# A change to a kernel

A Trainium2 kernel in raw Bass. Each change is traced through the code before it is run; then its result is given, and at the end why.

## The inputs

The reference program's inputs, by name, type and shape:

~~~text
L0_attn_X: float32 [2, 2048, 512]
L0_attn_ln_g: float32 [512]
L0_attn_ln_b: float32 [512]
L0_attn_Wq: float32 [512, 512]
L0_attn_bq: float32 [512]
L0_attn_Wk: float32 [512, 512]
L0_attn_bk: float32 [512]
L0_attn_Wv: float32 [512, 512]
L0_attn_bv: float32 [512]
L0_attn_Wo: float32 [512, 512]
L0_attn_bo: float32 [512]
L0_ffn_gate_up_packed: int32 [2816, 64]
L0_ffn_gate_up_scales: float16 [4, 2816]
L0_ffn_down_packed: int32 [512, 176]
L0_ffn_down_scales: float16 [11, 512]
~~~

## The kernel

This version passes the check below. Parts that the changes do not touch are left out, as marked.

~~~python
import concourse.bass as bass
import concourse.mybir as mybir
F32 = mybir.dt.float32
F32R = mybir.dt.float32r
F16 = mybir.dt.float16
BF16 = mybir.dt.bfloat16
I32 = mybir.dt.int32
U16 = mybir.dt.uint16
ALU = mybir.AluOpType
ACT = mybir.ActivationFunctionType
AX = mybir.AxisListType
B, S, D, H, DH = 2, 2048, 512, 16, 32
T = B * S
I = 1408
IC = I // 128
KC = D // 128
NT = T // 512
SC = float(1.0 / (32.0 ** 0.5))
NEG = -1.0e30
XS = 256.0
BASE = 16512
C0 = 7936
WD0 = C0 + 45056
A0 = C0 + 90112
X0 = A0 + 45056
H0 = X0 + 32768
XB0 = H0 + 20480
XR0 = XB0 + 8192
QS0 = A0
KP0 = C0 + 65536
LAG = 9
NE = 4
class Signal:
    def __init__(self, nc, name, step=1):
        self.sem, self.step, self.n, self.turn = nc.alloc_semaphore(name), step, 0, {}
    def up(self, key=None):
        self.n += self.step
        if key is not None:
            self.turn[key] = self.n
        return self.sem, self.step
    def at(self, key):
        return self.sem, self.turn.get(key, 0)
    def now(self):
        return self.sem, self.n
    def mark(self, key):
        self.turn[key] = self.n
class Ring:
    def __init__(self, banks):
        self.banks, self.took, self.place = banks, [], {}
    def take(self, key):
        if key not in self.place:
            self.place[key] = len(self.took)
            self.took.append(key)
        n = self.place[key]
        return self.banks[n % len(self.banks)], self.took[n - len(self.banks)] if n >= len(self.banks) else None
    def of(self, key):
        return self.banks[self.place[key] % len(self.banks)]
class Eng:
    def __init__(self, e):
        self.e, self.seen = e, {}
    def wait_ge(self, sem, value):
        if self.e is not None:
            assert value > 0, sem.name
            if self.seen.get(sem.name, 0) < value:
                self.seen[sem.name] = value
                self.e.wait_ge(sem, value)
    def then_inc(self, sem, value):
        return self
    def matmul(self, *a, **k):
        return self.e.matmul(*a, **k) if self.e else self
    def transpose(self, *a, **k):
        return self.e.transpose(*a, **k) if self.e else self
    def activation(self, *a, **k):
        return self.e.activation(*a, **k) if self.e else self
    def tensor_tensor(self, *a, **k):
        return self.e.tensor_tensor(*a, **k) if self.e else self
    def tensor_scalar(self, *a, **k):
        return self.e.tensor_scalar(*a, **k) if self.e else self
    def scalar_tensor_tensor(self, *a, **k):
        return self.e.scalar_tensor_tensor(*a, **k) if self.e else self
    def tensor_copy(self, *a, **k):
        return self.e.tensor_copy(*a, **k) if self.e else self
    def reduce_max(self, *a, **k):
        return self.e.reduce_max(*a, **k) if self.e else self
    def reciprocal(self, *a, **k):
        return self.e.reciprocal(*a, **k) if self.e else self
    def bn_stats(self, *a, **k):
        return self.e.bn_stats(*a, **k) if self.e else self
    def bn_aggr(self, *a, **k):
        return self.e.bn_aggr(*a, **k) if self.e else self
    def memset(self, *a, **k):
        return self.e.memset(*a, **k) if self.e else self
    def affine_select(self, *a, **k):
        return self.e.affine_select(*a, **k) if self.e else self
    def block_transpose(self, *a):
        return self.e.transpose(*a) if self.e else self
    def dma_start(self, *a, **k):
        return self.e.dma_start(*a, **k) if self.e else self
class Prog:
    def __init__(self, nc, a):
        self.nc, self.a, self.nuid = nc, a, 0
        self.xa = nc.dram_tensor("xa", [T, D], F32).ap()
        self.xc = nc.dram_tensor("xc", [T, D], F32).ap()
        self.dg = nc.dram_tensor("dg", [IC, 128, 1024], F16).ap()
        self.dd = nc.dram_tensor("dd", [IC, 128, 2 * D], F32).ap()
        self.dk = nc.dram_tensor("dk", [32, 4 * S], F16).ap()
        bank = [nc.alloc_psum_tensor(f"ps{i}", [128, 512], F32) for i in range(2)]
        pair = [nc.alloc_psum_tensor(f"pp{i}", [128, 2, 512], F32) for i in range(3)]
        self.b = [bank[0][:, :], bank[1][:, :]] + [pair[i][:, n, :] for i in range(3) for n in range(2)]
        self.signals = []
        self.constants()
# ... lines 112 to 118 left out
        self.out = Out(self)
    def at(self, shape, dt, off):
        self.nuid += 1
        return self.nc.alloc_sbuf_tensor_at(f"sb{self.nuid}", list(shape), dt, offset=BASE + off)
    def sign(self, name, step=1):
        s = Signal(self.nc, name, step)
        self.signals.append(s)
        return s
    def constants(self):
        o = 0
        def take(shape, dt, size):
            nonlocal o
            t = self.at(shape, dt, o)
            o += (size + 31) // 32 * 32
            return t
# ... lines 134 to 138 left out
        self.ones = take([128, 32], F32, 128)
# ... lines 140 to 146 left out
        self.bias = take([128, 4, 4], F32, 64)
        self.bvb = take([128, 512], F32, 2048)
        self.bob = take([128, 512], F32, 2048)
        self.sg = take([128, 22, 4], F32, 352)
        self.sd = take([128, 4, 11], F32, 176)
        self.junk = take([128, 512], BF16, 1024)
        assert o <= C0
    def ffn_memory(self):
        self.wg = self.at([128, IC, KC, 2, 128], F16, C0 + 22528)
        self.wd = self.at([128, IC, 2, D], F32R, WD0)
        self.x1 = [self.at([128, KC, 512], F16, X0 + 8192 * i) for i in range(2)]
        self.x2 = [self.at([128, KC, 512], F16, X0 + 8192 * i + 4096) for i in range(2)]
        self.acc = [[self.at([128, 512], F32, A0 + 6144 * u + 2048 * i) for i in range(3)] for u in range(2)]
        self.tmp = [self.at([128, 512], F32, A0 + 12288 + 2048 * i) for i in range(2)]
        self.ysb = [self.at([128, 512], F32, A0 + 16384 + 2048 * i) for i in range(4)]
        self.h1 = [self.at([128, 512], F32R, H0 + 2048 * i) for i in range(3)]
        self.h2 = [self.at([128, 512], F32R, H0 + 6144 + 2048 * i) for i in range(3)]
        self.sil = [self.at([128, 512], F32, H0 + 12288 + 2048 * i) for i in range(2)]
        self.h = [self.at([128, 512], F32, H0 + 16384 + 2048 * i) for i in range(2)]
        self.xb = [self.at([128, 512], F32, XB0 + 2048 * i) for i in range(4)]
        self.xr = [self.at([128, 512], F32, XR0 + 2048 * i) for i in range(4)]
        self.marks = self.at([32, 4, 512], F16, H0)
        self.rows = self.at([16, 128], F32, XR0 + 7168)
        o = X0 + 16384
        self.pk = self.at([128, IC, 192], I32, o)
        self.vv = self.at([128, 4, 768], U16, o + 8448)
        self.w32 = [self.at([128, 4, 128], F32, XR0 + 2048 * i) for i in range(2)]
        self.t1 = [self.at([128, 384], U16, XR0 + 4096 + 1536 * i) for i in range(2)]
        self.sc16 = self.at([11, 2816 + 512], F16, A0 + 24576 + 13312)
        self.sc32 = self.at([11, 2816 + 512], F32, A0 + 24576)
    def attention_memory(self):
        self.qs = self.at([128, 4, 2, S], F16, QS0)
        self.ks = self.at([128, 4, 2, S], F16, C0)
        self.v = self.at([128, 16, D], F32, C0 + 32768)
        o = QS0 + 32768
        self.kp = [self.at([128, 4, S], F16, KP0), self.at([128, 4, S], F16, o)]
        self.qp = [self.at([128, 4, S], F16, o + 65536 - 49152 * i) for i in range(2)]
        self.avn = self.qs[:, :, :, :].rearrange("p g a s -> p g (a s)").bitcast(F32)
def rsqrt_dve(e, p, out, x, scale, eps, mult, w, done=None, key=None):
    V = p.V
    v, g, t = w[:, 0, :], w[:, 1, :], w[:, 2, :]
    e.wait_ge(*V.now())
    e.tensor_scalar(v, x, scale / mult ** 2, eps / mult ** 2, ALU.mult, ALU.add).then_inc(*V.up())
    yield
    e.wait_ge(*V.now())
    e.tensor_scalar(t.bitcast(I32), v.bitcast(I32), 1, None, ALU.logical_shift_right).then_inc(*V.up())
    yield
    e.wait_ge(*V.now())
# ... lines 195 to 207 left out
def norm_dve(e, p, ready, done, key, scale=1.0, eps=1e-5):
    V = p.V
    st, mv, rs, w = p.st, p.mv, p.rs, p.w4
    for tb in range(4):
# ... lines 212 to 219 left out
    for tb in range(4):
# ... lines 221 to 242 left out
        self.ring, self.Y = Ring(p.b[0:4]), p.b[4:8]
# ... lines 244 to 271 left out
        for tt in range(NT):
# ... lines 273 to 318 left out
    def norm_v(self, tt):
        return [("stat", tt, tb) for tb in range(4)] + [("isd", tt)] * 13
    def norm_a(self, tt):
        return [("apply", tt, tb) for tb in range(4)]
    def gated(self, n):
        return (self.last_h if n == NT * IC - 1 else self.h_made).at(n)
    def split(self, n):
        return (self.last_h2 if n == NT * IC - 1 else self.h2_made).at(n)
    def wide(self, m):
        return (self.scaled if m % 3 == 2 else self.widened).at(m)
    def final(self, tt):
        return self.ph == 1 and tt == NT - 1
    def finish_a(self, tt):
        return [("square", tt, tb) for tb in range(4)]
    def finish_v(self, tt):
        return [("rms", tt)] * 12
    def finish_y(self, tt):
        return [("last", tt, tb) for tb in range(4)]
    def slots(self, tt):
        out = {}
        def place(events, quarters, counts):
            events = list(events)
            for at, k in zip(quarters, counts):
                out.setdefault(at, []).extend(events[:k])
                events = events[k:]
            assert not events
        def v(*chunks):
            return [(i, c) for i in chunks for c in (0, 1)]
        def a(*chunks):
            return [(i, c) for i in chunks for c in (2, 3)]
# ... lines 349 to 361 left out
    def evacuated(self, tt, i, c, u):
        by = self.ev_act if c == 0 or (c == 1 and u == 1) else self.ev_dve
        return by.at((tt, i, c, u))
    def bank_free(self, key):
        what, *at = key
        if what == "group":
            return self.evacuated(*at)
        if what == "turn":
            return self.x2_made.at(tuple(at))
        i, part = divmod(at[0], 3)
        return self.w_kept.at(at[0]) if part < 2 else self.wl_kept.at(i)
    def acc_ready(self, n, c, u):
        tt, i = divmod(n, IC)
        if c == 2 and u == 1:
            return self.added.at(n)
        return self.evacuated(tt, i, c - 1, u) if not (c == 1 and u == 1) else self.ev_act.at((tt, i, 0, 1))
def ffn_pe(e, p, f):
    ring = f.ring
    for what, *at in f.plan:
# ... lines 381 to 428 left out
        elif what == "down":
# ... lines 430 to 436 left out
            if i == 0 and tt == 0:
                e.wait_ge(*(f.vec_kept.at(0) if f.deq else p.out.y_made.at((1, 15))))
            if f.deq:
                e.wait_ge(*f.wl_kept.at(i))
# ... lines 441 to 443 left out
            e.matmul(y, h1[:, c], p.wd[:, i, 1, :], start=False, stop=False)
            e.matmul(y, h2[:, c], p.wd[:, i, 0, :], start=False, stop=i == IC - 1).then_inc(*f.down_done.up((n, tb)))
def widen_act(e, p, f, m):
    i, part = divmod(m, 3)
    if part == 2:
        return
    o = 384 * (i % 2) + 128 * part
    e.wait_ge(p.V.sem, f.decoded.turn.get(i, 0))
    if m >= 2:
        e.wait_ge(*f.w_turned.at(m - 2))
    e.activation(p.w32[m % 2][:, :, :].rearrange("p g (q b) -> p g q b", b=4),
                 p.vv[:, :, o:o + 128].bitcast(F16).rearrange("p b (g q) -> p g q b", g=4), ACT.Copy,
                 scale=16384.0).then_inc(*f.widened.up(m))
def ffn_act(e, p, f, plan):
    for what, *at in plan:
        if what == "scales":
            e.wait_ge(*f.sc_in.at("all"))
            e.activation(p.sc32[0:4, 0:2816], p.sc16[0:4, 0:2816], ACT.Copy).then_inc(*f.sc_wide.up(0))
            e.activation(p.sc32[0:11, 2816:3328], p.sc16[0:11, 2816:3328], ACT.Copy, scale=16384.0).then_inc(
                *f.sc_wide.up(1))
            e.wait_ge(*f.sc_turned.at(0))
            e.activation(p.sg[:, :, :].rearrange("p a b -> p (a b)"), p.b[4][:, 0:88], ACT.Copy,
                         scale=1.0 / XS).then_inc(
                *f.sc_kept.up(0))
            e.wait_ge(*f.sc_turned.at(1))
            e.activation(p.sd[:, :, :].rearrange("p a b -> p (a b)"), p.b[5][:, 0:44], ACT.Copy).then_inc(
                *f.sc_kept.up(1))
        elif what == "turn":
            tt, c = at
            e.wait_ge(*f.turned.at((tt, c)))
            if tt >= 2 and c == 0:
                e.wait_ge(*f.gu_done.at((tt - 2, IC - 1, KC - 1, 1)))
            e.activation(p.x1[tt % 2][:, c, :], f.ring.of(("turn", tt, c)), ACT.Copy, scale=XS).then_inc(
                *f.x1_made.up((tt, c)))
        elif what == "scaled":
            widen_act(e, p, f, at[0])
        elif what == "weight":
# ... lines 481 to 483 left out
            if part < 2:
                e.activation(p.wg[:, IC - 1 - i, :, part, :], bank.rearrange("p (g o) -> p g o", g=4), ACT.Copy).then_inc(
                    *f.w_kept.up(at[0]))
            else:
                e.activation(p.wd[:, i, 0, :], bank, ACT.Copy).then_inc(*f.w_kept.up(at[0]))
            if at[0] + 2 < 3 * IC:
                widen_act(e, p, f, at[0] + 2)
# ... lines 491 to 586 left out
def ffn_dve(e, p, f, plan, gens):
    V = p.V
    for what, *at in plan:
# ... lines 590 to 606 left out
        elif what == "turn":
# ... lines 608 to 611 left out
            e.scalar_tensor_tensor(p.x2[tt % 2][:, c, :], f.ring.of(("turn", tt, c)), XS, p.x1[tt % 2][:, c, :],
                                   ALU.mult, ALU.subtract).then_inc(*f.x2_made.up((tt, c)))
        elif what == "weight":
            i, part = divmod(at[0], 3)
            if part == 2:
                e.wait_ge(*f.w_kept.at(at[0]))
                e.tensor_tensor(p.wd[:, i, 1, :], f.ring.of(("weight", at[0])), p.wd[:, i, 0, :],
                                ALU.subtract).then_inc(*f.wl_kept.up(i))
        elif what == "vectors":
            e.wait_ge(*f.vec_turned.at(0))
            e.tensor_copy(p.bias[:, :, :].rearrange("p a b -> p (a b)"), p.b[7][:, 0:16]).then_inc(*f.vec_kept.up(0))
            e.wait_ge(*f.vec_kept.now())
            e.tensor_scalar(p.bias[:, 2, :], p.bias[:, 2, :], SC, None, ALU.mult).then_inc(*f.vec_kept.up(1))
        elif what == "evac":
            tt, i, c, u = at
            n = tt * IC + i
            if c == 0 or (c == 1 and u == 1):
                continue
            a = p.acc[u][n % 3][:, :]
            e.wait_ge(*f.gu_done.at((tt, i, c, u)))
            if f.deq:
                e.wait_ge(*f.sc_kept.at(0))
            e.wait_ge(*f.acc_ready(n, c, u))
            e.scalar_tensor_tensor(a, f.ring.of(("group", *at)), p.sg[:, IC * u + i, c:c + 1], a, ALU.mult,
                                   ALU.add).then_inc(*f.ev_dve.up((tt, i, c, u)))
        elif what == "settle":
            if f.ph == 1:
                for q in range(4):
                    e.wait_ge(*p.out.stored[q].at((1, 3)))
        elif what == "silu":
# ... lines 642 to 644 left out
            elif n == NT * IC - 1:
                e.wait_ge(*f.silu_done.at(n))
                e.wait_ge(*f.ev_dve.at((NT - 1, IC - 1, 3, 1)))
                e.wait_ge(*f.h2_made.at(n - 2))
                e.tensor_tensor(p.h[n % 2][:, :], p.sil[n % 2][:, :], p.acc[1][n % 3][:, :], ALU.mult).then_inc(
                    *f.last_h.up(n))
        elif what == "h2" and at[0] == NT * IC - 1:
# ... lines 652 to 675 left out
def isd_dve(e, p, f, tt):
    yield from rsqrt_dve(e, p, p.rs[:, :], p.mv[:, :, 1], 1.0, 1e-5, 1.0, p.w4)
    e.wait_ge(*p.V.now())
    e.scalar_tensor_tensor(p.w4[:, 0, :], p.mv[:, :, 0], -1.0, p.rs[:, :], ALU.mult, ALU.mult).then_inc(*f.isd_made.up(tt))
    yield
def gate_dve(e, p, f, n):
    e.wait_ge(*f.silu_done.at(n))
    e.wait_ge(*f.ev_dve.at((n // IC, n % IC, 3, 1)))
    if n >= 2:
        e.wait_ge(*f.h2_made.at(n - 2))
    e.tensor_tensor(p.h[n % 2][:, :], p.sil[n % 2][:, :], p.acc[1][n % 3][:, :], ALU.mult).then_inc(*f.h_made.up(n))
def constants_pool(e, p):
    c = p.set_signals
    e.memset(p.idf[:, :], 0.0).then_inc(*c.up("i0"))
    e.memset(p.mS[:, :], 0.0).then_inc(*c.up("s0"))
    e.memset(p.mT[:, :], 0.0).then_inc(*c.up("t0"))
    e.memset(p.ones[:, :], 1.0).then_inc(*c.up())
    e.wait_ge(*c.at("i0"))
    e.affine_select(out=p.idf[:, :], in_=p.idf[:, :], compare_op=ALU.not_equal, fill=1.0, base=0,
                    pattern=[[-1, 128]], channel_multiplier=1).then_inc(*c.up("identity"))
    e.wait_ge(*c.at("s0"))
    e.affine_select(out=p.mS[:, :], in_=p.mS[:, :], compare_op=ALU.is_ge, fill=NEG, base=0,
                    pattern=[[-1, 128]], channel_multiplier=1).then_inc(*c.up())
# ... lines 699 to 705 left out
    for s in range(2):
        e.wait_ge(*c.now())
        e.affine_select(out=p.marks[:, :, :], in_=p.marks[:, :, :], compare_op=ALU.not_equal, fill=1.0,
                        base=-4 * s, pattern=[[-1, 4], [0, 512]], channel_multiplier=1).then_inc(*c.up("marks"))
def halves(f, n):
    if f.deq and n < IC:
        return (slice(0, 256), (n, "half")), (slice(256, 512), n)
    return (slice(0, 512), n),
def ffn_pool(e, p, f, plan):
    for what, *at in plan:
# ... lines 716 to 744 left out
        elif what == "silu":
            n = at[0]
            if not (f.deq and n < IC) and n < NT * IC - 1:
# ... lines 748 to 751 left out
                if n == IC:
                    e.wait_ge(*f.h_made.at(n - 1))
                e.tensor_tensor(p.h[n % 2][:, :], p.sil[n % 2][:, :], p.acc[1][n % 3][:, :], ALU.mult).then_inc(
                    *f.h_made.up(n))
        elif what == "last" and at[0] < NT - 1:
# ... lines 757 to 759 left out
            e.wait_ge(*f.res_in.at(tt))
            e.tensor_tensor(x, x, p.ysb[tb][:, :], ALU.add).then_inc(*f.x_out.up((tt, tb)))
        elif what == "h2" and at[0] < NT * IC - 1:
            n = at[0]
            e.wait_ge(*f.h1_made.at(n))
            if n >= 3:
                e.wait_ge(*f.down_done.at((n - 3, 3)))
            for x, key in halves(f, n):
                e.tensor_tensor(p.h2[n % 3][:, x], p.h[n % 2][:, x], p.h1[n % 3][:, x], ALU.subtract).then_inc(
                    *f.h2_made.up(key))
def weight_pieces(p, i):
    return ((p.wg[:, IC - 1 - i, :, :, :].rearrange("p a b c -> p (a b c)"), p.dg[i]),
            (p.wd[:, i, :, :].rearrange("p a b -> p (a b)").bitcast(F32), p.dd[i]))
def ffn_load_sp(e, p, f, tt):
    if tt >= 1:
        e.wait_ge(*f.turned.at((tt - 1, KC - 1)))
    if f.ph == 1:
        e.wait_ge(*p.out.stored[tt % 4].at((tt // 4, 3)))
    for tb in range(4):
        e.dma_start(p.xb[tb][:, :], f.src[tt, tb]).then_inc(*f.x_in.up(tt))
def first_sp(e, p, f):
    a = p.a
    ffn_load_sp(e, p, f, 0)
    e.dma_start(p.sc16[0:4, 0:2816], a["L0_ffn_gate_up_scales"]).then_inc(*f.sc_in.up())
    e.dma_start(p.sc16[0:11, 2816:3328], a["L0_ffn_down_scales"]).then_inc(*f.sc_in.up("all"))
    gu = a["L0_ffn_gate_up_packed"].rearrange("(u i p) w -> u p i w", u=2, p=128)
    for u in range(2):
# ... lines 787 to 790 left out
    for n, name in enumerate(("ln_g", "ln_b", "bq", "bk")):
        e.dma_start(p.rows[4 * n:4 * n + 4, :], a[f"L0_attn_{name}"].rearrange("(c p) -> c p", p=128)).then_inc(
            *f.vec_in.up())
    e.dma_start(p.bvb[:, :], a["L0_attn_bv"].partition_broadcast(128)).then_inc(*f.vec_in.up())
    e.dma_start(p.bob[:, :], a["L0_attn_bo"].partition_broadcast(128)).then_inc(*f.vec_in.up("all"))
    e.wait_ge(*p.set_signals.at("marks"))
# ... lines 797 to 832 left out
class Qkv:
    def __init__(self, p):
        self.p = p
        self.raw = [[p.at([128, KC, D], F32, o) for o in raw]
                    for raw in ((A0 + 24576, A0 + 32768, A0 + 65536), (C0 + 24576, C0, XR0))]
        o = QS0 + 32768
        self.wh = [p.at([128, KC, D], F32R, o + 16384 * i) for i in range(3)]
        self.wl = [p.at([128, KC, D], F32R, o + 16384 * i + 8192) for i in range(3)]
        self.wh[2], self.wl[2] = self.wl[2], self.wh[2]
        self.xnt = [p.at([128, 512], F32, KP0 + 16384 + 2048 * i) for i in range(2)]
        self.q32 = [p.at([128, 512], F32, KP0 + 20480 + 2048 * i) for i in range(2)]
        xo = [KP0, o + 49152]
        self.xh = [p.at([128, KC, 512], F32R, xo[i]) for i in range(2)]
        self.xl = [p.at([128, KC, 512], F32R, xo[i] + 8192) for i in range(2)]
        self.x_in = p.sign("q_x_in", 16)
        self.w_in = [p.sign(f"q_w_in{n}", 16) for n in range(3)]
        names = ("normed", "turned", "xnt_made", "xh_made", "xl_made", "wh_made", "wl_made", "proj_done", "q_wide",
                 "q_hi", "q_lo", "v_made")
        (self.normed, self.turned, self.xnt_made, self.xh_made, self.xl_made, self.wh_made, self.wl_made,
         self.proj_done, self.q_wide, self.q_hi, self.q_lo, self.v_made) = (p.sign("q_" + x) for x in names)
        self.src = p.xa.rearrange("(b n t p) d -> b n t p d", b=B, t=4, p=128)
        self.ring = [Ring(p.b[2:8]) for _ in range(B)]
    def load_sp(self, e, b, tt):
        p = self.p
        e.wait_ge(*p.f[0].stored.at(4 * b + tt))
        if tt:
            e.wait_ge(*self.turned.at((b, tt - 1, 3)))
        for tb in range(4):
            e.dma_start(p.xb[tb][:, :], self.src[b, tt, tb]).then_inc(*self.x_in.up((b, tt)))
    def weight_sp(self, e, b, n):
        w = self.p.a["L0_attn_" + ("Wq", "Wk", "Wv")[n]].rearrange("(c p) n -> p c n", p=128)
        e.dma_start(self.raw[b][n][:, :, :], w).then_inc(*self.w_in[n].up(b))
    def norm(self, e, b, tt):
        yield from norm_dve(e, self.p, self.x_in.at((b, tt)), self.normed, (b, tt), 1.0 + 1e-5, 1e-10)
    def order(self, b):
        f = self.p.f[0]
        tail = (f.finish_a(NT - 1), f.finish_v(NT - 1), f.finish_y(NT - 1)) if b == 0 else ([], [], [])
        yield "turn", 0, 0
        yield "turn", 0, 1
        yield "split", 1, 0
        yield "turn", 0, 2
        yield "turn", 0, 3
        yield "split", 0, 0
        yield "load", 1
        yield "split", 1, 1
        yield "split", 0, 1
        yield "split", 1, 2
        yield "split", 1, 3
        yield "split", 0, 2
        yield "split", 0, 3
        if b == 0:
            yield from (("split", 2, c) for c in range(KC))
        yield from (("tail", x) for x in tail[0])
        if b == 0:
            yield from [("norm", 1)] * 8
        beside = {1: [("tail", x) for x in tail[1] + tail[2]] + [("norm", 1)] * 8}
        if b:
            beside.update({4: [("split", 2, 0), ("split", 2, 1)], 5: [("split", 2, 2)], 6: [("split", 2, 3)]})
        for tt in range(4):
            norms = 24 if tt < 3 else 0
            if tt == 3:
                yield "stack", 0
            for g in range(8 if tt < 3 else 2):
                yield "features", tt, g // 2, 1 - g % 2
                if tt == 0:
                    yield from beside.get(g, ())
                    norms -= (8 if b else 16) if g == 1 else 0
                for _ in range(4):
                    if norms:
                        norms -= 1
                        yield "norm", tt + 1
            if tt < 3:
                for tb in range(4):
                    yield "values", tt, tb
                    yield "turn", tt + 1, tb
            if tt < 2:
                yield "load", tt + 2
    def bank_free(self, b, key):
        what, *at = key
        if what == "features":
            return self.q_wide.at((b, *at))
        return self.v_made.at((b, *at))
def qkv_project(e, p, b, tt, key, lh, ll, rh, rl):
    q = p.qkv
    bank, before = q.ring[b].take(key)
# ... lines 918 to 928 left out
def values_pe(e, p, b, tt, tb):
    q, i, c0 = p.qkv, tt % 2, slice(128 * tb, 128 * tb + 128)
    e.wait_ge(*q.wl_made.at((b, 2, 3)))
    yield from qkv_project(e, p, b, tt, ("values", tt, tb), lambda c: q.xh[i][:, c, c0], lambda c: q.xl[i][:, c, c0],
                           lambda c: q.wh[2][:, c, :], lambda c: q.wl[2][:, c, :])
def features_pe(e, p, b, tt, f, n):
    q, i, fs = p.qkv, tt % 2, slice(128 * f, 128 * f + 128)
    e.wait_ge(*q.wl_made.at((b, n, f)))
    yield from qkv_project(e, p, b, tt, ("features", tt, f, n), lambda c: q.wh[n][:, c, fs],
                           lambda c: q.wl[n][:, c, fs], lambda c: q.xh[i][:, c, :], lambda c: q.xl[i][:, c, :])
def qkv_pe(e, p, b):
    q = p.qkv
    for what, *at in q.order(b):
# ... lines 942 to 954 left out
        elif what == "features":
            tt, f, n = at
            if tt == 0 and f == 0 and n == 1:
                if b == 0:
                    e.wait_ge(*p.f[0].y_copied.at((NT - 1, 3)))
                else:
                    e.wait_ge(*p.out.y_made.at((0, 15)))
            for _ in features_pe(e, p, b, *at):
                pass
# ... lines 964 to 966 left out
def qkv_act(e, p, b):
    q = p.qkv
    for what, *at in q.order(b):
        if what == "turn":
# ... lines 971 to 977 left out
            e.activation(q.xnt[c % 2][:, :], p.b[c % 2], ACT.Identity, scale=p.bias[:, 0, c:c + 1],
                         bias=p.bias[:, 1, c:c + 1]).then_inc(*q.xnt_made.up((b, tt, c)))
        elif what == "split":
            n, f = at
            x = slice(128 * f, 128 * f + 128)
            e.wait_ge(*q.w_in[n].at(b))
            if n == 2 and b:
                for s in p.out.stored[0:2]:
                    e.wait_ge(*s.at((0, 3)))
            if n == 0:
                e.wait_ge(*q.wl_made.at((b, 1, f)))
            e.activation(q.wh[n][:, :, x], q.raw[b][n][:, :, x], ACT.Copy).then_inc(*q.wh_made.up((b, n, f)))
        elif what == "tail":
            ffn_act(e, p, p.f[0], at)
        elif what == "features":
            features_act(e, p, b, *at)
def features_act(e, p, b, tt, f, n):
    q = p.qkv
    s = (4 * tt + f) * 2 + 1 - n
    e.wait_ge(*q.proj_done.at((b, "features", tt, f, n)))
    if s >= 2:
        e.wait_ge(*q.q_lo.at((b, *divmod(s // 2 - 1, 4), n)))
    e.activation(q.q32[s % 2][:, :], q.ring[b].of(("features", tt, f, n)), ACT.Identity,
                 scale=SC if n == 0 else 1.0, bias=p.bias[:, 2 + n, f:f + 1]).then_inc(
        *q.q_wide.up((b, tt, f, n)))
def qkv_dve(e, p, b):
    q = p.qkv
    gens = {}
    for what, *at in q.order(b):
        if what == "turn":
            tt, c = at
            i = tt % 2
            e.wait_ge(*q.xnt_made.at((b, tt, c)))
            if c == 0 and tt >= 2:
                e.wait_ge(*q.proj_done.at((b, "values", tt - 2, 3)))
            elif c == 0 and tt == 1 and b:
                for s in p.out.stored:
                    e.wait_ge(*s.at((0, 3)))
            elif c == 0 and tt == 0 and b == 0:
                e.wait_ge(*p.f[0].w_out.at("all"))
            e.tensor_copy(q.xh[i][:, c, :], q.xnt[c % 2][:, :]).then_inc(*q.xh_made.up((b, tt, c)))
            e.wait_ge(*q.xh_made.now())
            e.tensor_tensor(q.xl[i][:, c, :], q.xnt[c % 2][:, :], q.xh[i][:, c, :], ALU.subtract).then_inc(
                *q.xl_made.up((b, tt, c)))
        elif what == "split":
            n, f = at
            x = slice(128 * f, 128 * f + 128)
            e.wait_ge(*q.wh_made.at((b, n, f)))
            e.tensor_tensor(q.wl[n][:, :, x], q.raw[b][n][:, :, x], q.wh[n][:, :, x], ALU.subtract).then_inc(
                *q.wl_made.up((b, n, f)))
        elif what == "tail":
            ffn_dve(e, p, p.f[0], at, gens)
        elif what == "norm":
            if at[0] not in gens:
                gens[at[0]] = q.norm(e, b, at[0])
            next(gens[at[0]], 0)
        elif what == "features":
            features_dve(e, p, b, *at)
        elif what == "values":
            values_dve(e, p, b, *at)
def features_dve(e, p, b, tt, f, n):
    q = p.qkv
    s = ((4 * tt + f) * 2 + 1 - n) % 2
    e.wait_ge(*q.q_wide.at((b, tt, f, n)))
    if b == 0 and f == 2:
        e.wait_ge(*p.f[0].final_out.at((NT - 1, 0)))
    e.tensor_copy((p.qs, p.ks)[n][:, f, 0, 512 * tt:512 * tt + 512], q.q32[s][:, :]).then_inc(
        *q.q_hi.up((b, tt, f, n)))
def values_dve(e, p, b, tt, tb):
    q = p.qkv
    e.wait_ge(*q.proj_done.at((b, "values", tt, tb)))
    e.tensor_tensor(p.v[:, 4 * tt + tb, :], q.ring[b].of(("values", tt, tb)), p.bvb[:, :], ALU.add).then_inc(
        *q.v_made.up((b, tt, tb)))
def qkv_pool(e, p, b):
    q = p.qkv
    for what, *at in q.order(b):
        if what == "tail":
            ffn_pool(e, p, p.f[0], at)
        elif what == "features":
            features_pool(e, p, b, *at)
def features_pool(e, p, b, tt, f, n):
    q = p.qkv
    s = ((4 * tt + f) * 2 + 1 - n) % 2
    dst, ts = (p.qs, p.ks)[n], slice(512 * tt, 512 * tt + 512)
    e.wait_ge(*q.q_hi.at((b, tt, f, n)))
    e.tensor_tensor(dst[:, f, 1, ts], q.q32[s][:, :], dst[:, f, 0, ts], ALU.subtract).then_inc(
        *q.q_lo.up((b, tt, f, n)))
def qkv_sp(e, p, b):
    q = p.qkv
    for what, *at in q.order(b):
        if what == "load":
            q.load_sp(e, b, at[0])
        elif what == "tail":
            ffn_sp(e, p, p.f[0], at)
        elif what == "stack":
            p.att.stack_sp(e, b, 0, slice(0, 1536), "first")
# ... lines 1074 to 1101 left out
    def bank(self, b, n, j):
        s, w = 4 * n + j, self.wide[b]
        if s < w:
            return 3 + (s + 1) % 3, s - 3
        k = (s - w) % 6
        return (k, s - 6 if s >= w + 6 else None) if k < 3 else (3 + (w + k + 1) % 3, s - 6)
    def place(self, n):
        g = 3 * len(self.steps) // 4
        if n < g:
            return n % NE, n - NE
        i = (n - g) % (NE + 2)
        return i, n - NE - 2 if n >= g + NE + 2 else g - NE + i if i < NE else None
    def offset(self, n):
        hg, qt, kt = self.steps[n]
        return max(0, kt - 4 * qt) * 128
# ... lines 1117 to 1137 left out
    def last_step(self, hg):
        return 40 * hg + 39
# ... lines 1140 to 1168 left out
        def unit():
            got = next(units, None)
            if got is None:
                return False
            for ev in got[0]:
                if ev[0] == "rows":
                    rowed.add(ev[1:])
                out.append(ev)
                if ev == ("rows", 0, 1):
                    out.append(("stack", 1))
            spent[0] += got[1]
            return True
        def advance(w):
            work[0] += w
            if parts:
                out.append(parts.pop(0))
                spent[0] += 450 if out[-1][0] == "invert" else 0
            while spent[0] < min(first + work[0] * pace * 2, 40000 + work[0] * pace) and unit():
                pass
# ... lines 1188 to 1194 left out
        for tb in range(4):
# ... lines 1196 to 1198 left out
        first = spent[0]
# ... lines 1200 to 1227 left out
        after = out[out.index(("rows", 3, 3)):]
# ... lines 1229 to 1232 left out
    def sum_up(self, out, parts, n):
        out.append(("total", n))
        hg, qt, kt = self.steps[n]
        if kt == 4 * qt + 3:
            parts += [("invert", hg, qt, c) for c in range(3)] + [("none",)] * 4 + [("level", hg, qt)]
class MaxRing:
    def __init__(self, p):
        self.banks, self.took, self.place, self.prev, self.at = [p.b[0], p.b[1]], [], {}, {}, -1
        self.third = p.b[2]
        self.last = {}
    def begin(self):
        if len(self.banks) == 2:
            self.banks.append(self.third)
    def take(self, key):
        if key not in self.place:
            self.at = (self.at + 1) % len(self.banks)
            self.place[key] = self.at
            self.prev[key] = self.last.get(self.at)
            self.last[self.at] = key
        return self.of(key), self.prev[key]
    def of(self, key):
        return (self.banks + [self.third])[self.place[key]]
def att_bank_free(p, b, key):
    return p.att.max_red.at((b, *key[1:])) if key[0] == "max" else p.att.row_kept.at((b, *key[1:]))
def att_pe(e, p, b):
    t, q = p.att, p.qkv
    ring, AV, RS = t.mring[b], p.b[6], p.b[7]
    values = {}
# ... lines 1261 to 1464 left out
def add_steps(e, p, b, n, made, many=2):
    t, off = p.att, p.att.offset(n)
    for h in range(4 // many):
        c = slice(many * h, many * h + many)
        e.wait_ge(*t.av_done.at((b, n - 1)))
        e.wait_ge(*t.exp_done.at((b, n, many * h + many - 1)))
        x = t.E[t.place(n - 1)[0]][:, c, off:512]
        e.tensor_tensor(x, x, t.E[t.place(n)[0]][:, c, off:512], ALU.add).then_inc(*made.up((b, n, h)))
# ... lines 1473 to 1493 left out
def att_sp(e, p, b):
    t = p.att
    for what, *at in t.plan[b]:
        if what == "stack":
            t.stack_sp(e, b, at[0], slice(0 if at[0] else 1536, S))
        elif what == "rows":
# ... lines 1500 to 1503 left out
            if s.n:
                e.wait_ge(*s.now())
            e.wait_ge(*t.row_kept.at((b, hg, qt)))
            for j in range(1, 4):
                e.dma_start(p.qp[i][96:128, j, x], p.qp[i][96:128, 0, x]).then_inc(*s.up((b, hg, qt)))
        elif what == "wo":
            for j in range(4):
                e.wait_ge(*t.stacked[1][j].at((b, 3)))
            e.dma_start(p.out.wraw[:, :, :], p.a["L0_attn_Wo"].rearrange("(c p) n -> p c n", p=128)).then_inc(
                *p.out.w_in.up(b))
class Out:
    def __init__(self, p):
        self.p = p
        o = QS0 + 32768
        self.wraw = p.at([128, KC, D], F32, C0)
        self.wh, self.wl = (p.at([128, KC, D], F32R, C0 + 8192 + 8192 * i) for i in range(2))
        self.ah = [p.at([128, KC, 512], F32R, x) for x in (KP0, o)]
        self.al = [p.at([128, KC, 512], F32R, x + 8192) for x in (KP0, o)]
        self.xr = [[p.at([128, 512], F32, (o + 32768 if i < 12 or b == 0 else XR0 - 24576) + 2048 * i)
                    for i in range(16)] for b in range(B)]
        self.w_in = p.sign("o_w_in", 16)
        self.x_in = [p.sign(f"o_x_in{q}", 16) for q in range(4)]
        self.stored = [p.sign(f"o_stored{q}", 16) for q in range(4)]
        (self.wh_made, self.low_made, self.ah_made, self.al_made, self.biased, self.done, self.y_made) = (
            p.sign("o_" + x) for x in ("wh_made", "low_made", "ah_made", "al_made", "biased", "done", "y_made"))
        self.src = p.xa.rearrange("(b n t p) d -> b n t p d", b=B, t=4, p=128)
        self.dst = p.xc.rearrange("(b n t p) d -> b n t p d", b=B, t=4, p=128)
    def beside(self, b):
        return [0, 0, 0] + [2] * 12 + [99]
def out_wo_act(e, p, b, c):
    o = p.out
    e.wait_ge(*o.w_in.at(b))
    e.activation(o.wh[:, c, :], o.wraw[:, c, :], ACT.Copy).then_inc(*o.wh_made.up((b, c)))
def out_wo_pool(e, p, b, c):
    o = p.out
    e.wait_ge(*o.wh_made.at((b, c)))
    e.tensor_tensor(o.wl[:, c, :], o.wraw[:, c, :], o.wh[:, c, :], ALU.subtract).then_inc(*o.low_made.up((b, "w", c)))
def out_split_act(e, p, b, q, c):
    o = p.out
    e.wait_ge(*p.att.normed.at((b, c, q)))
    if q >= 2:
        e.wait_ge(*o.done.at((b, 4 * (q - 2) + 3)))
    elif q == 1:
        e.wait_ge(*p.att.exp_done.at((b, 159, 3)))
    else:
        e.wait_ge(*p.att.exp_done.at((b, p.att.last_step(2), 3)))
    e.activation(o.ah[q % 2][:, c, :], p.avn[:, c, 512 * q:512 * q + 512], ACT.Copy).then_inc(*o.ah_made.up((b, q, c)))
def out_split_low(e, p, b, q, c, made):
    o = p.out
    e.wait_ge(*o.ah_made.at((b, q, c)))
    e.tensor_tensor(o.al[q % 2][:, c, :], p.avn[:, c, 512 * q:512 * q + 512], o.ah[q % 2][:, c, :],
                    ALU.subtract).then_inc(*made.up((b, q, c)))
def out_pe(e, p, b):
    o, t = p.out, p.att
    for n in range(16):
        q, tb = divmod(n, 4)
        i, c0 = q % 2, slice(128 * tb, 128 * tb + 128)
        if n >= 8:
            e.wait_ge(*o.y_made.at((b, n - 8)))
        elif n == 0:
            e.wait_ge(*t.max_red.at((b, "end")))
# ... lines 1565 to 1568 left out
        for c in range(KC):
# ... lines 1570 to 1573 left out
            k = e.matmul(p.b[n % 8], o.al[i][:, c, c0], o.wh[:, c, :], start=False, stop=c == KC - 1)
        k.then_inc(*o.done.up((b, n)))
def out_act(e, p, b):
    for n in range(0, 12, 4):
        for c in range(KC):
            out_split_act(e, p, b, n // 4 + 1, c)
    if b:
        e.wait_ge(*p.f[0].squared.at((NT - 1, 3)))
        e.activation(p.ss[:, :], p.ss[:, :], ACT.Silu, scale=0.0).then_inc(*p.f[1].squared.up("table"))
def out_dve(e, p, b):
    o = p.out
    beside = p.qkv.norm(e, 1, 0) if b == 0 else norm_dve(e, p, p.f[1].x_in.at(0), p.f[1].normed, (0,))
    for n in range(16):
        q, tb = divmod(n, 4)
        if tb == 0 and q < 3:
            for c in range(KC):
                out_split_low(e, p, b, q + 1, c, o.al_made)
        x = o.xr[b][n][:, :]
        e.wait_ge(*o.done.at((b, n)))
        e.wait_ge(*o.biased.at((b, n)))
        e.tensor_tensor(x, p.b[n % 8], x, ALU.add).then_inc(*o.y_made.up((b, n)))
        for _ in range(o.beside(b)[n]):
            next(beside, 0)
def out_pool(e, p, b):
    o = p.out
    for n in range(16):
        x = o.xr[b][n][:, :]
        e.wait_ge(*o.x_in[n // 4].at(b))
        e.tensor_tensor(x, x, p.bob[:, :], ALU.add).then_inc(*o.biased.up((b, n)))
def out_sp(e, p, b):
    o, t, f = p.out, p.att, p.f[1]
# ... lines 1605 to 1611 left out
        for tb in range(4):
# ... lines 1613 to 1616 left out
    e.wait_ge(*o.low_made.at((b, "w", 3)))
    if b == 0:
        for n in (1, 0, 2):
            p.qkv.weight_sp(e, 1, n)
    else:
        e.wait_ge(*p.f[0].w_out.at("all"))
    first = [x for i in range(IC) for x in ((i, 0), (i, 1)) if x[0] < IC - 1 and (x[1] == 0 or i < 5)]
    first += [(9, 1), (10, 1)]
    for n in range(16):
        if b == 1:
            for i, u in first[2 * n:2 * n + 2]:
                load_piece_sp(e, p, f, i, u)
            if n == 12:
                e.wait_ge(*o.done.at((1, 11)))
                for i in range(5, 9):
                    load_piece_sp(e, p, f, i, 1)
        e.wait_ge(*o.y_made.at((b, n)))
        e.dma_start(o.dst[b, n // 4, n % 4], o.xr[b][n][:, :]).then_inc(*o.stored[n // 4].up((b, 3)))
    if b == 1:
        load_piece_sp(e, p, f, IC - 1, 0)
def load_piece_sp(e, p, f, i, u):
    s, d = weight_pieces(p, i)[u]
    e.dma_start(s, d).then_inc(*(f.wg_in, f.wd_in)[u][i].up(0))
def tensor_program(e, p):
    ffn_pe(e, p, p.f[0])
    for b in range(B):
        qkv_pe(e, p, b)
        att_pe(e, p, b)
        out_pe(e, p, b)
    ffn_pe(e, p, p.f[1])
def vector_program(e, p):
    ffn_dve(e, p, p.f[0], p.f[0].plan, {})
    for b in range(B):
        qkv_dve(e, p, b)
        att_dve(e, p, b)
        out_dve(e, p, b)
    ffn_dve(e, p, p.f[1], p.f[1].plan, {})
def scalar_program(e, p):
    ffn_act(e, p, p.f[0], p.f[0].plan)
    for b in range(B):
        qkv_act(e, p, b)
        att_act(e, p, b)
        out_act(e, p, b)
    ffn_act(e, p, p.f[1], p.f[1].plan)
def gpsimd_program(e, p):
    constants_pool(e, p)
    ffn_pool(e, p, p.f[0], p.f[0].plan)
    for b in range(B):
        qkv_pool(e, p, b)
        att_pool(e, p, b)
        out_pool(e, p, b)
    ffn_pool(e, p, p.f[1], p.f[1].plan)
def sync_program(e, p):
    first_sp(e, p, p.f[0])
    ffn_sp(e, p, p.f[0], p.f[0].plan)
    for b in range(B):
        qkv_sp(e, p, b)
        att_sp(e, p, b)
        out_sp(e, p, b)
    ffn_sp(e, p, p.f[1], p.f[1].plan)
    e.wait_ge(*p.f[1].stored.at(NT - 1))
# ... lines 1678 to 1685 left out
        def _(e):
            sync_program(Eng(e), p)
        @block.tensor
        def _(e):
            tensor_program(Eng(e), p)
        @block.vector
        def _(e):
            vector_program(Eng(e), p)
        @block.scalar
        def _(e):
            scalar_program(Eng(e), p)
        @block.gpsimd
        def _(e):
            gpsimd_program(Eng(e), p)
_INS = ["L0_attn_X", "L0_attn_ln_g", "L0_attn_ln_b", "L0_attn_Wq", "L0_attn_bq", "L0_attn_Wk", "L0_attn_bk",
        "L0_attn_Wv", "L0_attn_bv", "L0_attn_Wo", "L0_attn_bo", "L0_ffn_gate_up_packed", "L0_ffn_gate_up_scales",
        "L0_ffn_down_packed", "L0_ffn_down_scales"]
def kernel(**inputs):
# ... lines 1704 to 1708 left out
    for name in _INS:
        x = np.ascontiguousarray(inputs[name])
        arrays[name] = x
        a[name] = nc.dram_tensor(name, x.shape, mybir.dt.from_np(x.dtype), kind="ExternalInput").ap()
    a["out"] = nc.dram_tensor("out", (B, S, D), F32, kind="ExternalOutput").ap()
# ... lines 1714 to 1717 left out
~~~

## The check

Each version is built for the chip and then run in the instruction-level simulator with its race detector on. The run must end, and the outputs must be finite and agree with the reference within bounds. A version can fail by a data race, a semaphore race, a deadlock, NaN or inf, wrong values, a read of memory that it has not written, or a refusal by the build. The simulator fills memory that was never written with NaN and refuses most reads of bytes that still belong to an earlier tile. The race detector takes semaphore waits and drains, with what follows from them, as order. Queue order serves between TensorE's matmuls and transposes, except in the row-tile case below; on another engine it does not order a compute instruction's write after an earlier compute instruction's read, whatever the distance. It also counts as data races, when nothing orders them, two engines on one PSUM bank and 32-partition quadrant, reads included; two matmuls from different row tiles of one tiling mode into one bank and quadrant; and two Pool instructions in which different Q7 cores both read or both write the same 16 partitions, the cores being counted from each operand's start partition. A wait on an engine's compute instruction covers its earlier compute instructions. Most reads of SBUF or PSUM bytes last written under another tensor's name are refused, padding included.

## Change 1, to the kernel above

~~~diff
--- before.py
+++ after.py
@@ -1,7 +1,6 @@
 import concourse.bass as bass
 import concourse.mybir as mybir
 F32 = mybir.dt.float32
-F32R = mybir.dt.float32r
 F16 = mybir.dt.float16
 BF16 = mybir.dt.bfloat16
 I32 = mybir.dt.int32
@@ -18,6 +17,8 @@
 SC = float(1.0 / (32.0 ** 0.5))
 NEG = -1.0e30
 XS = 256.0
+HS = 256.0
+PS = 64.0
 BASE = 16512
 C0 = 7936
 WD0 = C0 + 45056
@@ -102,7 +103,7 @@
         self.xa = nc.dram_tensor("xa", [T, D], F32).ap()
         self.xc = nc.dram_tensor("xc", [T, D], F32).ap()
         self.dg = nc.dram_tensor("dg", [IC, 128, 1024], F16).ap()
-        self.dd = nc.dram_tensor("dd", [IC, 128, 2 * D], F32).ap()
+        self.dd = nc.dram_tensor("dd", [IC, 128, 2 * D], F16).ap()
         self.dk = nc.dram_tensor("dk", [32, 4 * S], F16).ap()
         bank = [nc.alloc_psum_tensor(f"ps{i}", [128, 512], F32) for i in range(2)]
         pair = [nc.alloc_psum_tensor(f"pp{i}", [128, 2, 512], F32) for i in range(3)]
@@ -153,14 +154,14 @@
         assert o <= C0
     def ffn_memory(self):
         self.wg = self.at([128, IC, KC, 2, 128], F16, C0 + 22528)
-        self.wd = self.at([128, IC, 2, D], F32R, WD0)
+        self.wd = self.at([128, IC, 2, D], F16, WD0)
         self.x1 = [self.at([128, KC, 512], F16, X0 + 8192 * i) for i in range(2)]
         self.x2 = [self.at([128, KC, 512], F16, X0 + 8192 * i + 4096) for i in range(2)]
         self.acc = [[self.at([128, 512], F32, A0 + 6144 * u + 2048 * i) for i in range(3)] for u in range(2)]
         self.tmp = [self.at([128, 512], F32, A0 + 12288 + 2048 * i) for i in range(2)]
         self.ysb = [self.at([128, 512], F32, A0 + 16384 + 2048 * i) for i in range(4)]
-        self.h1 = [self.at([128, 512], F32R, H0 + 2048 * i) for i in range(3)]
-        self.h2 = [self.at([128, 512], F32R, H0 + 6144 + 2048 * i) for i in range(3)]
+        self.h1 = [self.at([128, 512], F16, H0 + 2048 * i) for i in range(3)]
+        self.h2 = [self.at([128, 512], F16, H0 + 6144 + 2048 * i) for i in range(3)]
         self.sil = [self.at([128, 512], F32, H0 + 12288 + 2048 * i) for i in range(2)]
         self.h = [self.at([128, 512], F32, H0 + 16384 + 2048 * i) for i in range(2)]
         self.xb = [self.at([128, 512], F32, XB0 + 2048 * i) for i in range(4)]
@@ -459,12 +460,13 @@
         if what == "scales":
             e.wait_ge(*f.sc_in.at("all"))
             e.activation(p.sc32[0:4, 0:2816], p.sc16[0:4, 0:2816], ACT.Copy).then_inc(*f.sc_wide.up(0))
-            e.activation(p.sc32[0:11, 2816:3328], p.sc16[0:11, 2816:3328], ACT.Copy, scale=16384.0).then_inc(
+            e.activation(p.sc32[0:11, 2816:3328], p.sc16[0:11, 2816:3328], ACT.Copy, scale=16384.0 * HS).then_inc(
                 *f.sc_wide.up(1))
             e.wait_ge(*f.sc_turned.at(0))
-            e.activation(p.sg[:, :, :].rearrange("p a b -> p (a b)"), p.b[4][:, 0:88], ACT.Copy,
-                         scale=1.0 / XS).then_inc(
-                *f.sc_kept.up(0))
+            e.activation(p.sg[:, 0:IC, :].rearrange("p a b -> p (a b)"), p.b[4][:, 0:44], ACT.Copy,
+                         scale=1.0 / XS).then_inc(*f.sc_kept.up("gate"))
+            e.activation(p.sg[:, IC:2 * IC, :].rearrange("p a b -> p (a b)"), p.b[4][:, 44:88], ACT.Copy,
+                         scale=1.0 / (XS * HS)).then_inc(*f.sc_kept.up(0))
             e.wait_ge(*f.sc_turned.at(1))
             e.activation(p.sd[:, :, :].rearrange("p a b -> p (a b)"), p.b[5][:, 0:44], ACT.Copy).then_inc(
                 *f.sc_kept.up(1))
@@ -622,6 +624,7 @@
             e.tensor_copy(p.bias[:, :, :].rearrange("p a b -> p (a b)"), p.b[7][:, 0:16]).then_inc(*f.vec_kept.up(0))
             e.wait_ge(*f.vec_kept.now())
             e.tensor_scalar(p.bias[:, 2, :], p.bias[:, 2, :], SC, None, ALU.mult).then_inc(*f.vec_kept.up(1))
+            e.tensor_scalar(p.bias[:, 0:2, :], p.bias[:, 0:2, :], PS, None, ALU.mult).then_inc(*f.vec_kept.up(2))
         elif what == "evac":
             tt, i, c, u = at
             n = tt * IC + i
@@ -689,7 +692,7 @@
     e.memset(p.idf[:, :], 0.0).then_inc(*c.up("i0"))
     e.memset(p.mS[:, :], 0.0).then_inc(*c.up("s0"))
     e.memset(p.mT[:, :], 0.0).then_inc(*c.up("t0"))
-    e.memset(p.ones[:, :], 1.0).then_inc(*c.up())
+    e.memset(p.ones[:, :], 1.0 / PS).then_inc(*c.up())
     e.wait_ge(*c.at("i0"))
     e.affine_select(out=p.idf[:, :], in_=p.idf[:, :], compare_op=ALU.not_equal, fill=1.0, base=0,
                     pattern=[[-1, 128]], channel_multiplier=1).then_inc(*c.up("identity"))
@@ -769,7 +772,7 @@
                     *f.h2_made.up(key))
 def weight_pieces(p, i):
     return ((p.wg[:, IC - 1 - i, :, :, :].rearrange("p a b c -> p (a b c)"), p.dg[i]),
-            (p.wd[:, i, :, :].rearrange("p a b -> p (a b)").bitcast(F32), p.dd[i]))
+            (p.wd[:, i, :, :].rearrange("p a b -> p (a b)"), p.dd[i]))
 def ffn_load_sp(e, p, f, tt):
     if tt >= 1:
         e.wait_ge(*f.turned.at((tt - 1, KC - 1)))
@@ -836,14 +839,14 @@
         self.raw = [[p.at([128, KC, D], F32, o) for o in raw]
                     for raw in ((A0 + 24576, A0 + 32768, A0 + 65536), (C0 + 24576, C0, XR0))]
         o = QS0 + 32768
-        self.wh = [p.at([128, KC, D], F32R, o + 16384 * i) for i in range(3)]
-        self.wl = [p.at([128, KC, D], F32R, o + 16384 * i + 8192) for i in range(3)]
+        self.wh = [p.at([128, KC, D], F16, o + 16384 * i) for i in range(3)]
+        self.wl = [p.at([128, KC, D], F16, o + 16384 * i + 8192) for i in range(3)]
         self.wh[2], self.wl[2] = self.wl[2], self.wh[2]
         self.xnt = [p.at([128, 512], F32, KP0 + 16384 + 2048 * i) for i in range(2)]
         self.q32 = [p.at([128, 512], F32, KP0 + 20480 + 2048 * i) for i in range(2)]
         xo = [KP0, o + 49152]
-        self.xh = [p.at([128, KC, 512], F32R, xo[i]) for i in range(2)]
-        self.xl = [p.at([128, KC, 512], F32R, xo[i] + 8192) for i in range(2)]
+        self.xh = [p.at([128, KC, 512], F16, xo[i]) for i in range(2)]
+        self.xl = [p.at([128, KC, 512], F16, xo[i] + 8192) for i in range(2)]
         self.x_in = p.sign("q_x_in", 16)
         self.w_in = [p.sign(f"q_w_in{n}", 16) for n in range(3)]
         names = ("normed", "turned", "xnt_made", "xh_made", "xl_made", "wh_made", "wl_made", "proj_done", "q_wide",
@@ -986,7 +989,7 @@
                     e.wait_ge(*s.at((0, 3)))
             if n == 0:
                 e.wait_ge(*q.wl_made.at((b, 1, f)))
-            e.activation(q.wh[n][:, :, x], q.raw[b][n][:, :, x], ACT.Copy).then_inc(*q.wh_made.up((b, n, f)))
+            e.activation(q.wh[n][:, :, x], q.raw[b][n][:, :, x], ACT.Copy, scale=PS).then_inc(*q.wh_made.up((b, n, f)))
         elif what == "tail":
             ffn_act(e, p, p.f[0], at)
         elif what == "features":
@@ -998,7 +1001,7 @@
     if s >= 2:
         e.wait_ge(*q.q_lo.at((b, *divmod(s // 2 - 1, 4), n)))
     e.activation(q.q32[s % 2][:, :], q.ring[b].of(("features", tt, f, n)), ACT.Identity,
-                 scale=SC if n == 0 else 1.0, bias=p.bias[:, 2 + n, f:f + 1]).then_inc(
+                 scale=(SC if n == 0 else 1.0) / PS ** 2, bias=p.bias[:, 2 + n, f:f + 1]).then_inc(
         *q.q_wide.up((b, tt, f, n)))
 def qkv_dve(e, p, b):
     q = p.qkv
@@ -1023,8 +1026,8 @@
             n, f = at
             x = slice(128 * f, 128 * f + 128)
             e.wait_ge(*q.wh_made.at((b, n, f)))
-            e.tensor_tensor(q.wl[n][:, :, x], q.raw[b][n][:, :, x], q.wh[n][:, :, x], ALU.subtract).then_inc(
-                *q.wl_made.up((b, n, f)))
+            e.scalar_tensor_tensor(q.wl[n][:, :, x], q.raw[b][n][:, :, x], PS, q.wh[n][:, :, x], ALU.mult,
+                                   ALU.subtract).then_inc(*q.wl_made.up((b, n, f)))
         elif what == "tail":
             ffn_dve(e, p, p.f[0], at, gens)
         elif what == "norm":
@@ -1046,8 +1049,8 @@
 def values_dve(e, p, b, tt, tb):
     q = p.qkv
     e.wait_ge(*q.proj_done.at((b, "values", tt, tb)))
-    e.tensor_tensor(p.v[:, 4 * tt + tb, :], q.ring[b].of(("values", tt, tb)), p.bvb[:, :], ALU.add).then_inc(
-        *q.v_made.up((b, tt, tb)))
+    e.scalar_tensor_tensor(p.v[:, 4 * tt + tb, :], q.ring[b].of(("values", tt, tb)), 1.0 / PS ** 2, p.bvb[:, :], ALU.mult,
+                           ALU.add).then_inc(*q.v_made.up((b, tt, tb)))
 def qkv_pool(e, p, b):
     q = p.qkv
     for what, *at in q.order(b):
@@ -1516,9 +1519,9 @@
         self.p = p
         o = QS0 + 32768
         self.wraw = p.at([128, KC, D], F32, C0)
-        self.wh, self.wl = (p.at([128, KC, D], F32R, C0 + 8192 + 8192 * i) for i in range(2))
-        self.ah = [p.at([128, KC, 512], F32R, x) for x in (KP0, o)]
-        self.al = [p.at([128, KC, 512], F32R, x + 8192) for x in (KP0, o)]
+        self.wh, self.wl = (p.at([128, KC, D], F16, C0 + 8192 + 8192 * i) for i in range(2))
+        self.ah = [p.at([128, KC, 512], F16, x) for x in (KP0, o)]
+        self.al = [p.at([128, KC, 512], F16, x + 8192) for x in (KP0, o)]
         self.xr = [[p.at([128, 512], F32, (o + 32768 if i < 12 or b == 0 else XR0 - 24576) + 2048 * i)
                     for i in range(16)] for b in range(B)]
         self.w_in = p.sign("o_w_in", 16)
@@ -1533,6 +1536,8 @@
 def out_wo_act(e, p, b, c):
     o = p.out
     e.wait_ge(*o.w_in.at(b))
+    e.activation(o.wraw[:, c, :], o.wraw[:, c, :], ACT.Copy, scale=PS).then_inc(*o.wh_made.up())
+    e.wait_ge(*o.wh_made.now())
     e.activation(o.wh[:, c, :], o.wraw[:, c, :], ACT.Copy).then_inc(*o.wh_made.up((b, c)))
 def out_wo_pool(e, p, b, c):
     o = p.out
@@ -1591,7 +1596,7 @@
         x = o.xr[b][n][:, :]
         e.wait_ge(*o.done.at((b, n)))
         e.wait_ge(*o.biased.at((b, n)))
-        e.tensor_tensor(x, p.b[n % 8], x, ALU.add).then_inc(*o.y_made.up((b, n)))
+        e.scalar_tensor_tensor(x, p.b[n % 8], 1.0 / PS ** 2, x, ALU.mult, ALU.add).then_inc(*o.y_made.up((b, n)))
         for _ in range(o.beside(b)[n]):
             next(beside, 0)
 def out_pool(e, p, b):
~~~

### Trace

1. Hunks in the diff's order.
 - `F32R` goes; `HS = 256.0` and `PS = 64.0` come.
 - DRAM `dd` becomes F16, with the same shape.
 - `wd` becomes F16 at the same `WD0`. `h1` and `h2` become F16 at unchanged offsets.
 - `scales`: the down scale is multiplied by HS, and the `sg` copy is split in two with a key "gate" on `sc_kept`.
 - `vectors`: one more `tensor_scalar` on `bias[:, 0:2, :]`, `vec_kept` key 2.
 - `ones` becomes 1/PS.
 - `weight_pieces` loses its bitcast.
 - Qkv `wh`, `wl`, `xh`, `xl` become F16; the weight split is scaled by PS; the q, k and v evacuations are scaled by 1/PS².
 - Out `wh`, `wl`, `ah`, `al` become F16; `wraw` is scaled in place; `y_made` is produced by a `scalar_tensor_tensor`.

2. Is the scale algebra consistent? The bias rows are ln_g, ln_b, bq, bk, from the `rows` DMA order. Scaling rows 0:2 by 64 makes `xnt` 64·xn, and `wh`+`wl` is 64·W. PSUM then holds 4096·xW. q takes SC/4096 plus `bias[:, 2]`, which already carries SC. k takes 1/4096, and v takes 1/4096 plus `bvb`. The row sums use `ones` = 1/64; if their inverse normalises `avn` (the lines are left out), `avn` is 64 times the true value. Wo is scaled by 64, so the output is divided by 4096 before x is added. This is consistent. In the FFN the up scale carries 1/(XS·HS) and the down scale carries HS, which cancel. The lines that apply `sd` are left out.

3. New `vectors` instruction: is its input ready? `tensor_copy` raises `vec_kept` to 1, and `e.wait_ge(*f.vec_kept.now())` waits for 1 before both `tensor_scalar` instructions. They touch rows 2 and 0:2, which are disjoint. The consumer is ACT in the qkv turn. Its exact wait is left out, but the transposed data descends from far later DVE instructions, and a wait on one of those covers this one.

4. `sc_kept`: key "gate" is 1, key 0 is 2, key 1 is 3. The DVE evacuation waits `f.sc_kept.at(0)`, now 2, which covers both halves of `sg`. Both copies read `b[4]` after `sc_turned.at(0)`: columns 0:44 and 44:88, destinations of 11·4 = 44 each. The shapes agree.

5. `wraw` in place: ACT waits `w_in.at(b)`, multiplies, waits `wh_made.now()`, then copies to `wh`. The Pool subtraction waits `wh_made.at((b, c))`, so it sees the scaled `wraw`. The extra increment per chunk shifts the keyed values consistently, since `at` reads recorded turns. The next writer of those bytes, `weight_sp` into `raw[1][1]` at C0, follows `low_made.at((b, "w", 3))`. Closed.

6. Operand legality: `scalar_tensor_tensor` in `values_dve` and `out_dve` has one PSUM input and one SBUF input, on VectorE. The Trainium skill's PSUM page allows at most one tensor input from PSUM there, and this keeps it. Matmul operand pairs are F16 on both sides in the printed down and out products. The `weight_pieces` copy is F16 to F16 with 1024 elements on each side, so no cast on the SP queue.

7. Address map, in bytes past C0. `wd` formerly used 2·512·4 = 4096 per piece, so piece i lay at 45056 + 4096i, ending at 90112. Now a piece is 2048 bytes and lies at 45056 + 2048i, ending at 67584. The DRAM reload order was written against these places, so does each reload still hit free bytes?
 - Old pieces 5 to 8 covered 65536 to 81920. That is exactly `Out.ah[0]` and `Out.al[0]`, since KP0 = C0 + 65536. `out_sp` loads them behind `e.wait_ge(*o.done.at((1, 11)))`.
 - Old pieces 9 and 10 covered 81920 to 90112, past `al[0]`, and were loaded without that wait through `first += [(9, 1), (10, 1)]`.
 - New piece 9 is 63488 to 65536, the end of the `v` area.
 - New piece 10 is 65536 to 67584, the first half of `ah[0]`, which as F16 spans 65536 to 69632 (chunks c = 0 and 1 are 65536 to 67584).

8. When does piece (10, 1) go out? `first` holds (0,0),(0,1),…,(4,0),(4,1), ten entries; then (5,0) to (9,0), five; then (9,1) at index 15 and (10,1) at index 16. `first[2 * n:2 * n + 2]` at n = 0 gives (0,0),(0,1); at n = 7 indices 14 and 15; at n = 8 index 16. So the DMA for (10, 1) is issued at n = 8, in b = 1. The last wait SP performed before it is `o.y_made.at((1, 7))`, from the end of trip n = 7.

9. Who uses `ah[0]` then? PE takes `i = q % 2`. Trips n = 8 to 11 have q = 2 and i = 0, and the printed reads follow `o.al[i]` with `ah` beside it. ACT writes `ah[0]` for q = 2 in `out_split_act` after `done.at((1, 3))`. `out_split_low` on DVE also reads `ah[0]` for q = 2, but is issued at n = 4, so `y_made` (1, 7) covers it. For the matmuls n = 8 to 11, `y_made` (1, 7) follows only `done` (1, 7). Nothing SP has waited for follows matmul 8 to 11. The left-out lines 1605 to 1616 stand before the n loop, so they are unlikely to wait for these. The `done.at((1, 11))` wait comes at n = 12, after the DMA.
 The result is that a DMA writes `wd` piece 10 over `ah[0][:, 0:2, :]`, while TensorE reads those bytes for output blocks 8 to 11, with no order. The exact product lines for `ah` are left out, but apart from forming `al` in `out_split_low`, `ah` has no likely purpose other than this product.

10. Do other shifted pieces add to it? Pieces 5 to 8 of `wd` now lie at 55296 to 63488 in the `v` area and are loaded at n = 12, late enough. Pieces 1 to 4 move lower inside the same `v` area. `wg` piece 10, at 22528, lay in the old `wl` and now lies past it. In phase 0, `xh[0]` at KP0 waits `w_out.at("all")` on DVE before its first write, which covers the DMA reads of the moved piece 10. Only (10, 1) is exposed.

11. Weighing: the scaling is coherent, and the added instructions have their waits. The shrunken `wd` stride moved piece 10 onto `ah[0]` while its reload is still issued at n = 8. The missing order exists on every schedule. A late read could also find the bytes under `wd`'s name or give wrong blocks 8 to 11, but those outcomes depend on timing. The race detector should report the unordered DMA write against the PE reads first.

Verdict before the run: it fails with a data race (chance of passing: 4 in 100).

### Result

The version failed with a data race.

~~~text
RaceCondition: Single-core race (core 0)
READ(sb74_122) without proper synchronization with prior op WRITE(sb79_127) which is Activation instruction #660, but this READ is only synchronized with Activation instructions through #659.
Prior Instruction I-27142 : ACT Activation wait:S[q_wl_made]>=3 out=[dt.float16@sb79_127_set+128:[[2048, 128], [512, 4], [1, 128]]] in=[dt.float32@sb73_121_set+128:[[2048, 128], [512, 4], [1, 128]], 0, 64, 0] func=ActivationFunctionType.Copy  update:S[q_wh_made]++1
Current Instruction I-27143 : ACT Activation out=[dt.float16@sb80_128_set+256:[[2048, 128], [512, 4], [1, 128]]] in=[dt.float32@sb74_122_set+256:[[2048, 128], [512, 4], [1, 128]], 0, 64, 0] func=ActivationFunctionType.Copy  update:S[q_wh_made]++1
~~~

## Trying a fix

The current read, split (1, 2), takes `raw[0][1]` (sb74) at A0+32768. The prior write, split (0, 1), fills `wh[0]` (sb79) at `o`, the same address, waiting only for `q_wl_made` 3, the low part (1, 1). In F32R both strides were 2048 bytes, so column block f replaced only block f. F16 halves the stride: chunk 1 of f = 1 writes bytes 1280 to 1536, columns 320 to 383 of raw block 2, not yet read. After the swap, `wl[2]` overlays `raw[0][2]` with the same slip. More waits would serialise the splits and leave `wl[2]` overwriting its own input, so both need separate bytes: the freed 4096 at 12288 in their own slots. Steps 7 to 9 found piece 10's reload over `ah[0]`; it belongs behind `done.at((1, 11))`.

~~~diff
--- before.py
+++ after.py
@@ -840,5 +840,5 @@
                     for raw in ((A0 + 24576, A0 + 32768, A0 + 65536), (C0 + 24576, C0, XR0))]
         o = QS0 + 32768
-        self.wh = [p.at([128, KC, D], F16, o + 16384 * i) for i in range(3)]
+        self.wh = [p.at([128, KC, D], F16, o + 16384 * i + (12288, 0, 12288)[i]) for i in range(3)]
         self.wl = [p.at([128, KC, D], F16, o + 16384 * i + 8192) for i in range(3)]
         self.wh[2], self.wl[2] = self.wl[2], self.wh[2]
@@ -1627,5 +1627,5 @@
         e.wait_ge(*p.f[0].w_out.at("all"))
     first = [x for i in range(IC) for x in ((i, 0), (i, 1)) if x[0] < IC - 1 and (x[1] == 0 or i < 5)]
-    first += [(9, 1), (10, 1)]
+    first += [(9, 1)]
     for n in range(16):
         if b == 1:
@@ -1634,5 +1634,5 @@
             if n == 12:
                 e.wait_ge(*o.done.at((1, 11)))
-                for i in range(5, 9):
+                for i in (5, 6, 7, 8, 10):
                     load_piece_sp(e, p, f, i, 1)
         e.wait_ge(*o.y_made.at((b, n)))
~~~

`wh[0]` moves to A0+45056 and `wl[2]` to A0+77824, each in the unused tail of its old slot and clear of every raw tensor. Earlier TensorE users of those bytes are likely covered by the first `turn` waits, and `stored[0:2]` covers the residual rows of batch 1. All eleven `wd` pieces still load once, piece 10 now after block 11. The remaining risk is a left-out line that relies on another F32R size, or a numeric bound, both hidden until now. Chance of passing: 77 in 100.

The patched version passed the check.

The pass bears out the new places and the later reload together; the reload hunk was not tested alone, and the patched version was not run on a chip. The patch cures the fault and keeps the change. It gives up an earlier load of piece 10. "Its old slot" is inexact: the tails belonged to `wl[0]` and `wh[2]`. The `turn` waits were a guess at left-out lines. The residual rows that `stored[0:2]` covers are those of batch 0, which lie under the weights of batch 1. More waits alone would not serialise the splits: split (0, 0) already writes into raw block 2, so ACT would have to wait there for the low part (1, 2), which needs a split that ACT issues later, and the kernel would deadlock unless the splits were reordered. `wl_made.at((b, 1, f))` is no longer needed for this overlay.

## Why change 1 failed

The rule comes from the check: an ACT read and an ACT write of the same bytes need a wait, a drain or what follows from one; queue order does not serve. Before the change, equal row strides made one wait per column block enough. A chip would be harmed too: by byte arithmetic and program order the K weights are destroyed before being read, even with perfect synchronisation.

The trace in hindsight. The forecast of a data race was right, but by a wrong cause: steps 7 to 9 decided it on `wd` piece 10, while the reported pair is in the Qkv split. Step 10, "Only (10, 1) is exposed", can stand only for the reloaded pieces that it counts; read for the whole change it is false, because the `raw[0][1]` and `raw[0][2]` overlays were exposed as well. In the latter, split (2, 0) writes bytes 1024–1280, which split (2, 2) reads. Step 11, DMA against "the PE reads first", is false: the first report is an ACT write against an ACT read. The piece 10 fault recounts correctly for the printed lines, but no run reported it, and the `ah` matmul line is left out; the patched version lacks it, since that load now follows `done.at((1, 11))`. Step 2's row-sum part and step 3's consumer wait rested on left-out lines.

To carry over. When a dtype changes size in one of two overlaid buffers that are used block by block, recompute each block's byte range in both layouts, because a wait per block index protects only while the bytes that a block overwrites are all bytes whose last read that wait covers. Equal layouts from the same start ensure this where the wait for a block covers that block's last read.
